# A change to a kernel

A Trainium2 kernel in raw Bass. Each change is traced through the code before it is run; then its result is given, and at the end why.

## The inputs

From the reference program:

~~~python
kernel_name = 'mk_macaron_d1_jaxref_r4_ee4b0e'
~~~

The reference program's inputs, by name, type and shape:

~~~text
L0_attn_x: float32 [1, 4096, 256]
L0_attn_mu_x: float32 [256]
L0_attn_W_x1: float32 [256, 160]
L0_attn_W_x2: float32 [256, 5, 32]
L0_attn_x_bias: float32 [5, 256]
L0_attn_W_r: float32 [256, 128]
L0_attn_W_w1: float32 [256, 64]
L0_attn_W_w2: float32 [64, 128]
L0_attn_b_w2: float32 [128]
L0_attn_W_k: float32 [256, 128]
L0_attn_W_v: float32 [256, 256]
L0_attn_W_g: float32 [256, 256]
L0_attn_u: float32 [16, 8]
L0_attn_gn_w: float32 [256]
L0_attn_gn_b: float32 [256]
L0_attn_W_o: float32 [256, 256]
L0_ffn_gate_w: float32 [15, 256]
L0_ffn_fc1_w: float32 [15, 512, 256]
L0_ffn_fc1_b: float32 [15, 512]
L0_ffn_geglu_mult: float32 [15, 256]
L0_ffn_fc2_w: float32 [15, 256, 256]
L0_ffn_fc2_b: float32 [15, 256]
L0_ffn_s_fc1_w: float32 [1024, 256]
L0_ffn_s_fc1_b: float32 [1024]
L0_ffn_s_geglu_mult: float32 [512]
L0_ffn_s_fc2_w: float32 [256, 512]
L0_ffn_s_fc2_b: float32 [256]
~~~

## The kernel

This version passes the check below. Parts that the changes do not touch are left out, as marked.

~~~python
import concourse.bass as bass
from concourse import mybir
from contextlib import ExitStack, contextmanager
FP32 = mybir.dt.float32
BF16 = mybir.dt.bfloat16
FP32R = mybir.dt.float32r
I32 = mybir.dt.int32
U32 = mybir.dt.uint32
ALU = mybir.AluOpType
ACT = mybir.ActivationFunctionType
AX = mybir.AxisListType.X
P = 128
T = 4096
D = 256
KD = D // P
# ... lines 16 to 18 left out
KF = F // P
FS = 512
KFS = FS // P
H = 16
DK = 8
DV = 16
# ... lines 25 to 28 left out
C = 512
NC = T // C
TC = C // P
# ... lines 32 to 37 stand in the diff
NBP = U * (NQ - 1) + 5 * WORDS
RW = D + 1 + E
GR = 8
# ... lines 41 to 43 left out
class Chain:
    def __init__(self, eng, sem):
        self.eng, self.sem, self.base, self.n = eng, sem, 0, 0
    def link(self, ins):
        self.n += 1
        ins.then_inc(self.sem, 1)
        self.eng.wait_ge(self.sem, self.base + self.n)
    @contextmanager
    def turns(self, i, count, per_turn):
        before = self.base + self.n
# ... lines 54 to 57 left out
def after(eng, sem, value):
    if not isinstance(value, int) or value > 0:
        eng.wait_ge(sem, value)
def bcast(ap, axis, n):
    ap = ap.unsqueeze(axis)
    shape = list(ap.shape)
    shape[axis] = n
    return ap.to_broadcast(shape)
def macaron_kernel(nc, x, mu_x, W_x1, W_x2, x_biasT, W_r, W_w1, W_w2, b_w2, W_k, W_v, W_g, u, gn_w, gn_b,
# ... lines 67 to 70 left out
    with ctx:
        def dram(name, shape, dt):
            return nc.dram_tensor(name, shape, dt, kind="Internal").ap()
        def sb(name, shape, dt=FP32, scope=ctx):
            return scope.enter_context(nc.sbuf_tensor(name, shape, dt))
        def ps(name, shape, dt=FP32, scope=ctx):
            return scope.enter_context(nc.psum_tensor(name, shape, dt))
# ... lines 78 to 89 left out
        ident = sb("ident", [P, P])
# ... lines 91 to 99 left out
        spare_row = sb("spare_row", [P, NB])
        turn_experts = sb("turn_experts", [1, NQ * WORDS], I32)
        def phase_experts(tag, x_src, sums):
# ... lines 103 to 110 stand in the diff
                return sem(f"{tag}r_{n}")
            s_w, s_gm, s_ws, s_ws2, s_iota, s_wfold, s_gate, s_copied = (
                s(n) for n in ("w", "gm", "ws", "ws2", "iota", "wfold", "gate", "copied"))
            s_cst, s_ident, s_braw, s_bpart, s_bout, s_bin = (
                s(n) for n in ("cst", "ident", "braw", "bpart", "bout", "bin"))
            s_x = [s(f"x{c}") for c in range(NC)]
            s_norma, s_normp = s("norma"), s("normp")
            s_st, s_sd, s_rs, s_tr, s_xT, s_sc, s_scsb, s_lg, s_lgsb = (
                s(n) for n in ("st", "sd", "rs", "tr", "xT", "sc", "scsb", "lg", "lgsb"))
            s_out, s_dve, s_hot, s_rank, s_exp, s_soft, s_pos, s_comb, s_scat = (
                s(n) for n in ("out", "dve", "hot", "rank", "exp", "soft", "pos", "comb", "scat"))
            s_h, s_ge, s_a, s_y, s_acc, s_whi, s_wlo, s_xhi, s_xlo, s_ahi, s_alo, s_fold = (
                s(n) for n in ("h", "ge", "a", "y", "acc", "whi", "wlo", "xhi", "xlo", "ahi", "alo", "fold"))
            s_w1, s_b1, s_routed, s_tail, s_ppos = (s(n) for n in ("w1", "b1", "routed", "tail", "ppos"))
            with ExitStack() as sc:
                def small(n, shape, dt=FP32):
                    return sb(f"{tag}_{n}", shape, dt, scope=sc)
                raw = KD * 2 * FS + KFS * D
                ws1 = w2[:, 0:KD * 2 * FS].rearrange("p (k f) -> p k f", k=KD)
# ... lines 130 to 169 left out
                st = [small(f"st{p}", [P, TC, 6]) for p in range(2)]
                mv = [small(f"mv{p}", [P, TC, 2]) for p in range(2)]
                sd = [small(f"sd{p}", [P, TC]) for p in range(2)]
                rs = [small(f"rs{p}", [P, TC]) for p in range(2)]
                nb = [small(f"nb{p}", [P, TC]) for p in range(2)]
                ph = [ps(f"{tag}_ph{q}", [P, 2, C], scope=sc) for q in range(2)]
                py = ps(f"{tag}_py", [P, TC, D], scope=sc)
# ... lines 177 to 207 left out
                def _(sp):
# ... lines 209 to 228 left out
                    if first:
                        sp.wait_ge(s_cst, 9)
                        for lo in range(0, RW, P):
                            hi = min(lo + P, RW)
                            sp.dma_start(xg_dram[NF * P:NB * P, lo:hi].rearrange("(b p) d -> p b d", p=P),
                                         bcast(ident[:, 0:hi - lo], 1, NB - NF)).then_inc(s_tail, 16)
# ... lines 235 to 240 left out
                        sp.dma_start(sums[1][0:T, :].rearrange("(p i) d -> p (i d)", p=P),
                                     x_src.rearrange("(p i) d -> p (i d)", p=P)).then_inc(s_copied, 16)
                    sp.wait_ge(s_wlo, 1)
                    sp.wait_ge(s_fold, KFS + 2)
# ... lines 245 to 263 left out
                def _(pool):
                    if first:
                        pool.memset(ident[:, :], 0.0).then_inc(s_ident, 1)
# ... lines 267 to 294 left out
                    for c in range(NC):
                        norm(c)
                        if c == 0:
# ... lines 298 to 314 left out
                            pool.wait_ge(s_iota, 9 if first else 5)
# ... lines 316 to 338 left out
                    pool.wait_ge(s_scat, 16 * (NT * TOPK + (3 if first else 0)))
                @block.vector
                def _(dve):
# ... lines 342 to 351 left out
                    def scales(c):
# ... lines 353 to 357 left out
                        dve.scalar_tensor_tensor(nb[p][:, :], mv[p][:, :, 0], -1.0, rs[p][:, :], ALU.mult,
                                                 ALU.mult).then_inc(s_rs, 1)
                    def find(c):
# ... lines 361 to 374 left out
                        dve.tensor_tensor(many[:, cs, :], rank[:, cs, :], hot[:, 2, cs, :], ALU.add).then_inc(s_hot, 1)
# ... lines 376 to 382 left out
                    def soften(n):
                        lo, hi = halves[n]
                        dve.tensor_tensor(tmp[:, lo:hi, :], logits[:, lo:hi, :], bcast(top[:, lo:hi, 0], 2, E),
                                          ALU.subtract).then_inc(s_soft, 1)
                    def shares(n):
# ... lines 388 to 396 left out
                        dve.scalar_tensor_tensor(xg[:, lo:hi, D + 1:RW], tmp[:, lo:hi, :], 0.5,
                                                 bcast(mass[:, lo:hi], 2, E), ALU.mult, ALU.mult).then_inc(s_comb, 1)
                    def count():
# ... lines 400 to 405 left out
                    def pads():
# ... lines 407 to 424 left out
                        dve.tensor_tensor(ppos[:, :], limit[:, :, 0], unused, ALU.add).then_inc(s_ppos, 1)
# ... lines 426 to 449 left out
                    def fill():
# ... lines 451 to 457 left out
                        dve.scalar_tensor_tensor(spare_row[:, :], filled[:, :], 1.0,
                                                 last_row[:, 0:1].to_broadcast([P, NB]), ALU.subtract,
                                                 ALU.mult).then_inc(s_routed, 1)
                    def fold_low():
                        dve.wait_ge(s_fold, KFS + 1)
                        dve.tensor_tensor(ws2s[:, 1, :, :], ws2[:, :, :], ws2s[:, 0, :, :].bitcast(FP32),
                                          ALU.subtract).then_inc(s_fold, 1)
                    def fold(lo, hi):
                        dve.wait_ge(s_gm, 16)
                        dve.wait_ge(s_w, 16 * E)
                        for n in range(lo, hi):
                            last = dve.tensor_scalar(w2[:, n * D:(n + 1) * D], w2[:, n * D:(n + 1) * D], gm[:, n:n + 1],
                                                     None, ALU.mult)
                        last.then_inc(s_wfold, 1)
                    def ws1_low():
                        dve.wait_ge(s_ws, 32)
                        dve.wait_ge(s_whi, 1)
                        dve.tensor_tensor(ws1s[:, 1, :, :], ws1[:, :, :], ws1s[:, 0, :, :].bitcast(FP32),
                                          ALU.subtract).then_inc(s_wlo, 1)
                    def x_low(c):
                        dve.wait_ge(s_xhi, c + 1)
                        dve.tensor_tensor(xTs[c % 2][:, 1, :, :], xT[c], xTs[c % 2][:, 0, :, :].bitcast(FP32),
                                          ALU.subtract).then_inc(s_xlo, 1)
                    def a_low(c, f):
                        dve.wait_ge(s_ahi, c * KFS + f + 1)
                        dve.tensor_tensor(aTs[:, 1, f, :], aT[f % 2][:, :], aTs[:, 0, f, :].bitcast(FP32),
                                          ALU.subtract).then_inc(s_alo, 1)
                    def turn(c, between=()):
                        for f in range(KFS):
                            dve.wait_ge(s_ge, c * KFS + f + 1)
                            after(dve, s_alo, c * KFS + f - 1)
# ... lines 489 to 502 stand in the diff
                            stats(c)
                        if 1 <= c <= NC:
# ... lines 505 to 507 left out
                        if c == 2 and first:
# ... lines 509 to 511 left out
                        if c == 8:
                            x_low(0)
# ... lines 514 to 516 left out
                    def positions():
                        count()
                        place(0)
                    def later():
                        if first:
# ... lines 522 to 540 left out
                def _(act):
# ... lines 542 to 551 left out
                    def turned(c):
                        act.wait_ge(s_tr, c + 1)
                        act.activation(xT[c], ph[c % 2][:, :, :], ACT.Copy).then_inc(s_xT, 1)
# ... lines 555 to 563 left out
                    def fold_high():
# ... lines 565 to 567 left out
                        act.wait_ge(s_fold, KFS)
# ... lines 569 to 573 left out
                    def halve(c):
                        act.wait_ge(s_y, c + 1)
                        after(act, s_out, 16 * c)
                        act.activation(xr[:, :, :], py[:, :, :], ACT.Copy, scale=0.5).then_inc(s_acc, 1)
                    def store(c):
                        act.wait_ge(s_acc, c + 1)
                        act.dma_start(sum_v[:, c * TC:(c + 1) * TC, :], xr[:, :, :]).then_inc(s_out, 16)
                    def x_high(c):
                        act.wait_ge(s_xT, c + 1)
                        after(act, s_h, (c - 1) * KFS)
                        act.activation(xTs[c % 2][:, 0, :, :], xT[c], ACT.Copy).then_inc(s_xhi, 1)
                    def a_high(c, f):
                        if f == 0:
                            after(act, s_y, c)
                        act.wait_ge(s_a, c * KFS + f + 1)
                        act.activation(aTs[:, 0, f, :], aT[f % 2][:, :], ACT.Copy).then_inc(s_ahi, 1)
                    def turn(c):
                        for f in range(KFS):
                            act.wait_ge(s_h, c * KFS + f + 1)
# ... lines 593 to 604 stand in the diff
                            store(c - 1)
                        if c == 0:
                            act.preload_act_table(ACT.Exp)
                            soft_part(1)
                            act.preload_act_table(ACT.Gelu)
                    if first:
                        act.wait_ge(s_cst, 1)
                    act.preload_act_table(ACT.Sqrt)
                    for c in range(NC + 4):
# ... lines 614 to 628 left out
                        if c == 5:
                            x_high(0)
# ... lines 631 to 635 left out
                    for c in range(NC):
                        turn(c)
# ... lines 638 to 644 stand in the diff
                        pe.wait_ge(s_norma, c + 1)
                        pe.wait_ge(s_normp, c + 1)
                        after(pe, s_xT, c - 1)
                        for k in range(KD):
                            for i in range(TC):
                                last = pe.transpose(ph[c % 2][:, k, i * P:(i + 1) * P],
                                                    xg[:, c * TC + i, k * P:(k + 1) * P], ident[:, :])
# ... lines 652 to 660 left out
                    def turn_s(c):
                        pe.wait_ge(s_scsb, c + 1)
                        after(pe, s_lgsb, c - 1)
                        pe.transpose(psL[c % 2], scT[c % 2], ident[:, :]).then_inc(s_lg, 1)
# ... lines 665 to 689 left out
                    def fc2(c):
                        if c == 0:
                            pe.wait_ge(s_fold, KFS + 2)
# ... lines 693 to 695 left out
                        pe.wait_ge(s_alo, (c + 1) * KFS)
# ... lines 697 to 715 left out
                    if first:
# ... lines 717 to 719 left out
                    for c in range(NC + 2):
# ... lines 721 to 725 left out
                            turn_s(c - 2)
                        if 4 <= c <= NC:
                            ranks(c - 4)
# ... lines 729 to 735 stand in the diff
            s_add = [s(f"add{q}") for q in range(2)]
            s_tr, s_xT, s_w1, s_h, s_ge, s_a, s_y, s_ysb, s_meta, s_share, s_total, s_b2, s_yb, s_ahi, s_alo, s_whi, s_wlo = (
                s(n) for n in ("tr", "xT", "w1", "h", "ge", "a", "y", "ysb", "meta", "share", "total", "b2", "yb", "ahi", "alo", "whi", "wlo"))
            with ExitStack() as sc:
# ... lines 740 to 750 left out
                ph = [ps(f"{tag}_eph{p}", [P, 2 * KF, P], scope=sc) for p in range(2)]
                py = [ps(f"{tag}_epy{p}", [P, D], scope=sc) for p in range(2)]
# ... lines 753 to 759 left out
                def at(h, q, ahead):
                    return h + (q + ahead) // U, (q + ahead) % U
# ... lines 762 to 769 left out
                def _(sp):
                    for b in range(NB):
# ... lines 772 to 775 left out
                        if b == 0:
                            sp.dma_start(b2[:, :], bcast(fc2_b.rearrange("e d -> (e d)"), 0, P)).then_inc(s_b2, 16)
                @block.gpsimd
                def _(pool):
# ... lines 780 to 785 stand in the diff
                            out=sums[b % 2][:, :], out_offset=bass.IndirectOffsetOnAxis(ap=sidx[b % R][:, 0:1], axis=0),
                            in_=y[b % R][:, :], in_offset=None, compute_op=ALU.add,
# ... lines 788 to 790 left out
                    if tag == "m2":
                        for n in range(4):
                            rows = slice(n * (T // 4), (n + 1) * (T // 4))
                            pool.dma_start(sums[0][rows, :].rearrange("(a r) d -> a (r d)", r=8),
                                           sums[1][rows, :].rearrange("(a r) d -> a (r d)", r=8),
                                           accum_op=ALU.add, max_dma_last_dim=8192).then_inc(s_total, 16)
                        pool.wait_ge(s_total, 64)
                @block.scalar
                def _(act):
                    def copy_w(h, q, e):
                        b = U * h + q
                        after(act, s_a, b - R + 1)
                        act.activation(w1s[q % R][:, :], w1[:, bass.ds(e * W1, W1)], ACT.Copy).then_inc(s_w1, 1)
                        act.wait_ge(s_in[q % R], 16 * (U // R * h + q // R + 1))
# ... lines 805 to 807 left out
                    def copy_x(h, q):
                        b = U * h + q
                        act.wait_ge(s_tr, b + 1)
                        act.activation(xT[q % 2][:, :, :], pT[q % 2][:, :, :], ACT.Copy).then_inc(s_xT, 1)
# ... lines 812 to 818 stand in the diff
                            last = act.activation(aT[q % 2][:, f, :], ph[q % 2][:, KF + f, :], ACT.Gelu,
                                                  bias=w1s[q % R][:, b1 + KF + f:b1 + KF + f + 1])
                        last.then_inc(s_ge, 1)
                    def a_high(h, q):
                        b = U * h + q
                        act.wait_ge(s_a, b + 1)
                        after(act, s_y, b - 1)
                        act.activation(aTs[q % 2][:, 0, :, :], aT[q % 2][:, :, :], ACT.Copy).then_inc(s_ahi, 1)
                    def w2_high(e):
                        act.activation(w2_of(w2s[0], e), w2_of(w2, e), ACT.Copy).then_inc(s_whi, 1)
                    def turn(h, first, last):
                        words = [word_of(act, h, 0)]
                        if first:
                            copy_w(0, 0, expert(act, words, 0))
                            copy_x(0, 0)
                        for q in range(U):
                            if not last or q + 1 < U:
                                copy_w(*at(h, q, 1), expert(act, words, q + 1))
# ... lines 837 to 843 stand in the diff
                                for e in range(2 * q, min(2 * q + 2, E)):
                                    w2_high(e)
                        if last:
                            a_high(h, U - 1)
                    turns(act, turn)
                @block.vector
                def _(dve):
                    def meta(h, q):
                        dve.wait_ge(s_in[q % R], 16 * (U // R * h + q // R + 1))
                        if not isinstance(h, int) or U * h + q >= R:
                            dve.wait_ge(s_add[(q - R) % 2], 16 * ((U // 2) * h + (q - R) // 2 + 1))
                        b = U * h + q
                        dve.scalar_tensor_tensor(sidx[q % R][:, :], xg[q % R][:, D:D + 1].bitcast(I32),
                                                 filled[:, bass.ds(b, 1)], spare_row[:, bass.ds(b, 1)], ALU.mult,
                                                 ALU.add).then_inc(s_meta, 1)
                    def product(h, q):
                        b = U * h + q
                        dve.wait_ge(s_ge, b + 1)
                        for f in range(KF):
                            last = dve.scalar_tensor_tensor(aT[q % 2][:, f, :], ph[q % 2][:, f, :],
                                                            w1s[q % R][:, b1 + f:b1 + f + 1], aT[q % 2][:, f, :],
                                                            ALU.add, ALU.mult)
# ... lines 866 to 872 stand in the diff
                        dve.wait_ge(s_whi, e + 1)
                        dve.tensor_tensor(w2_of(w2s[1], e), w2_of(w2, e), w2_of(w2s[0], e).bitcast(FP32),
                                          ALU.subtract).then_inc(s_wlo, 1)
                    def scale(h, q, e):
                        b = U * h + q
# ... lines 878 to 881 left out
                        dve.tensor_tensor(y[q % R][:, :], py[q % 2][:, :], b2[:, bass.ds(e * D, D)],
                                          ALU.add).then_inc(s_yb, 1)
                        dve.wait_ge(s_yb, b + 1)
                        dve.tensor_scalar(y[q % R][:, :], y[q % R][:, :], share[q % R][:, 0:1], None,
                                          ALU.mult).then_inc(s_ysb, 1)
                    def turn(h, first, last):
# ... lines 888 to 894 stand in the diff
                                words.append(word_of(dve, h, len(words)))
                            if not first or q >= 2:
                                scale(*at(h, q, -2), expert(dve, words, q - 2))
                            if first and q >= 1:
                                for e in range(2 * q - 2, min(2 * q, E)):
                                    w2_low(e)
                        if last:
                            a_low(h, U - 1)
                            for q in range(U - 2, U):
# ... lines 904 to 906 left out
                def _(pe):
                    def turn_x(h, q):
                        b = U * h + q
                        pe.wait_ge(s_in[q % R], 16 * (U // R * h + q // R + 1))
                        after(pe, s_xT, b - 1)
                        for k in range(KD):
                            last = pe.transpose(pT[q % 2][:, k, :], xg[q % R][:, k * P:(k + 1) * P], ident[:, :])
                        last.then_inc(s_tr, 1)
                    def fc1(h, q):
                        b = U * h + q
                        pe.wait_ge(s_w1, b + 1)
                        pe.wait_ge(s_xT, b + 1)
                        after(pe, s_a, b - 1)
                        for f in (2, 3, 0, 1):
                            for k in range(KD):
                                last = pe.matmul(ph[q % 2][:, f, :],
# ... lines 923 to 925 left out
                    def fc2_whole(h, q, e):
                        b = U * h + q
                        pe.wait_ge(s_a, b + 1)
                        after(pe, s_yb, b - 1)
                        for k in range(KF):
                            last = pe.matmul(py[q % 2][:, :], aT[q % 2][:, k, :],
                                             w2[:, bass.ds(e * (KF * D) + k * D, D)],
                                             start=k == 0, stop=k == KF - 1)
# ... lines 934 to 940 stand in the diff
                            last = pe.matmul(py[q % 2][:, :], aTs[q % 2][:, i, k, :],
                                             w2s[j][:, bass.ds(e * (KF * D) + k * D, D)],
                                             start=t == 0, stop=t == len(terms) - 1)
                        last.then_inc(s_y, 1)
                    def turn(h, first, last):
                        words = [word_of(pe, h, 0)]
                        for q in range(U):
                            if not last or q + 1 < U:
# ... lines 949 to 952 left out
                            if first and q >= 2:
                                fc2_whole(*at(h, q, -2), expert(pe, words, q - 2))
                            elif not first:
                                fc2(*at(h, q, -2), expert(pe, words, q - 2))
                        if first:
                            pe.wait_ge(s_whi, E)
                            pe.wait_ge(s_wlo, E)
                        if last:
                            for q in range(U - 2, U):
                                fc2(h, q, expert(pe, words, q))
                    turn_x(0, 0)
                    turns(pe, turn)
        def phase_attention():
            names = ("w", "cst", "xsum", "st", "sd", "rs", "nb", "y", "tr", "yc", "yT", "dl", "dm", "xx", "low", "lowT", "mu0", "mu1", "tm0", "tm1", "xi0", "xi1",
                     "rps", "kps", "vps", "w1p", "w2p", "gps", "ca", "rT", "kT", "rk", "cp", "cs", "v", "rep", "bo", "w1T", "ew",
                     "dec", "sg", "spread", "kv", "S", "P", "o", "oadd", "sq", "gv", "gsd", "gs", "z", "ztr",
                     "wo", "x2", "dve",
                     "oT", "otr", "on", "ga", "pre",
                     "l_sum", "o_x1", "l_x1", "o_x2")
            S = {n: sem(f"t_{n}") for n in names}
            with ExitStack() as sc:
# ... lines 974 to 984 left out
                wv, wg, wo = (t(n, [P, KD, D]) for n in ("wv", "wg", "wo"))
                wvm = t("wvm", [P, KD * H])
# ... lines 987 to 993 left out
                st = t("st", [P, TC, 6])
                mv = t("mv", [P, TC, 2])
                sd = t("sd", [P, TC])
                nm = t("nm", [P, TC])
                rs = t("rs", [P, TC])
                nb = t("nb", [P, TC])
# ... lines 1000 to 1028 left out
                psO = ps("t_psO", [P, KD, C], scope=sc)
                psV = [ps(f"t_psV{q}", [P, C], scope=sc) for q in range(2)]
# ... lines 1031 to 1050 left out
                def _(sp):
                    with nc.allow_non_contiguous_dma(reason="small per-channel vectors"):
# ... lines 1053 to 1069 left out
                        for dst, src in loads:
                            sp.dma_start(dst, src).then_inc(S["w"], 16)
# ... lines 1072 to 1097 left out
                def _(pool):
# ... lines 1099 to 1110 left out
                    def x_sum(n):
                        pool.wait_ge(S["l_sum"], 32 * (n + 1))
                        after(pool, S["y"], n)
# ... lines 1114 to 1127 stand in the diff
                            after(pool, S[("gps", "w1p")[i]], n)
                        else:
                            pool.wait_ge(S[("rps", "kps", "vps")[i - 2]], n + 1)
                        pool.tensor_tensor(xi[i % 2][:, k, :], tm[:, k, :], yT[:, k, 1:C + 1],
                                           ALU.add).then_inc(S[("xi0", "xi1")[k]], 1)
                    def bonus(n):
# ... lines 1134 to 1136 left out
                        pool.tensor_tensor(rk[:, :], rT[n % 2][:, :], kT[n % 2][:, :], ALU.mult).then_inc(S["rk"], 1)
                    def weigh(n):
# ... lines 1139 to 1141 left out
                        pool.tensor_tensor(bo[n % 2][:, :, :].rearrange("p i (h v) -> p (i h) v", v=DV),
                                           vs[n % 2][:, :, :].rearrange("p i (h v) -> p (i h) v", v=DV),
                                           bcast(cs[:, :], 2, DV), ALU.mult).then_inc(S["bo"], 1)
                    def read(n, v):
# ... lines 1146 to 1150 left out
                        pool.tensor_tensor(Pr[v % 8][:, :], St[:, v, 0:C], rT[n % 2][:, :], ALU.mult).then_inc(S["P"], 1)
                    def normalised(n):
                        pool.wait_ge(S["gs"], n + 1)
                        o_h = o[:, :, :].rearrange("p i (h v) -> p (i h) v", v=DV)
                        pool.tensor_tensor(o_h, o_h, bcast(gs[:, :], 2, DV), ALU.mult).then_inc(S["on"], 1)
                    def gated(n):
# ... lines 1157 to 1159 left out
                        pool.tensor_tensor(zT[:, :, :], oT[:, :, :], sg[n % 2][:, :, :], ALU.mult).then_inc(S["z"], 1)
# ... lines 1161 to 1196 left out
                def _(dve):
                    ch = Chain(dve, S["dve"])
                    o2_h = o2[:, :, :].rearrange("p i (h v) -> p (i h) v", v=DV)
                    def stats(src, st, mv, done):
                        for i in range(TC):
                            last = dve.bn_stats(st[:, i, :], src[:, i, :])
                        ch.link(last)
                        dve.memset(pad[:, 0:1], 0.0)
                        for i in range(TC):
                            last = dve.bn_aggr(mv[:, i, :], st[:, i, :])
                        last.then_inc(done, 1)
# ... lines 1208 to 1217 stand in the diff
                        dve.tensor_tensor(dl[:, :, :], yT[:, :, 0:C], yT[:, :, 1:C + 1], ALU.subtract).then_inc(S["dl"], 1)
                    def shifted(n):
                        dve.wait_ge(S["dm"], n + 1)
                        dve.tensor_tensor(xx[:, :, :], xx[:, :, :], yT[:, :, 1:C + 1], ALU.add).then_inc(S["xx"], 1)
                    def mix(n, i, k):
# ... lines 1223 to 1227 left out
                        dve.scalar_tensor_tensor(tm[:, k, :], psA[:, at, :], xb[:, k, order[i]:order[i] + 1],
                                                 dl[:, k, :], ALU.add, ALU.mult).then_inc(S[("tm0", "tm1")[k]], 1)
                    def recur(n, v):
# ... lines 1231 to 1234 left out
                        dve.tensor_tensor(psV[v % 2][:, :], psV[v % 2][:, :], kT[n % 2][:, :],
                                          ALU.mult).then_inc(S["kv"], 1)
# ... lines 1237 to 1239 left out
                        dve.tensor_tensor_scan(St[:, v, 1:C + 1], dec[n % 2][:, :], psV[v % 2][:, :], St[:, v, 0:1],
                                               ALU.mult, ALU.add).then_inc(S["S"], 1)
                    def collect(n):
# ... lines 1243 to 1245 left out
                        dve.tensor_tensor(*(q.rearrange(f"p i ({w}) -> p i h v", h=H)
                                            for q, w in ((o[:, :, :], "h v"), (by_tok(0), "v h"),
                                                         (bo[n % 2][:, :, :], "h v"))),
                                          ALU.add).then_inc(S["oadd"], 1)
                    def variance(n):
                        dve.wait_ge(S["sq"], n + 1)
                        dve.tensor_reduce(gv[:, :], o2_h, AX, ALU.add).then_inc(S["gv"], 1)
# ... lines 1253 to 1256 left out
                    def residual(n):
                        dve.wait_ge(S["wo"], n + 1)
                        dve.wait_ge(S["l_x1"], 16 * (n + 1))
                        dve.tensor_tensor(xr[:, :, :], by_tok(2), xr[:, :, :], ALU.add).then_inc(S["x2"], 1)
                    def body(it):
# ... lines 1262 to 1290 left out
                        do(mix, it + 1, 0, 1)
                        do(recur, it, 5)
# ... lines 1293 to 1303 stand in the diff
                def _(act):
                    table = [None]
# ... lines 1306 to 1309 left out
                    def copy(dst, src, done):
                        act.activation(dst, src, ACT.Copy).then_inc(done, 1)
                    def scaled(dst, src, nb, rs, done):
                        for i in range(TC):
                            last = act.activation(dst[:, i, :], src[:, i, :], ACT.Identity, bias=nb[:, i:i + 1],
                                                  scale=rs[:, i:i + 1])
                        last.then_inc(done, 1)
                    def deviation(n):
                        load(ACT.Sqrt)
                        act.wait_ge(S["st"], n + 1)
                        after(act, S["nb"], n)
                        act.activation(nm[:, :], mv[:, :, 0], ACT.Copy, scale=-1.0)
                        act.activation(sd[:, :], mv[:, :, 1], ACT.Sqrt, bias=eps[:, 0:1]).then_inc(S["sd"], 1)
                    def norm(n):
                        act.wait_ge(S["nb"], n + 1)
# ... lines 1325 to 1401 left out
                    def head_deviation(n):
                        load(ACT.Sqrt)
                        act.wait_ge(S["gv"], n + 1)
                        act.activation(gv[:, :], gv[:, :], ACT.Sqrt, bias=eps[:, 0:1],
                                       scale=1.0 / DV).then_inc(S["gsd"], 1)
# ... lines 1407 to 1457 left out
                def _(pe):
                    def turn(dst, src):
                        for k in range(KD):
                            for i in range(TC):
                                last = pe.transpose(dst[:, k, i * P:(i + 1) * P], src[:, i, k * P:(k + 1) * P],
                                                    ident[:, :])
                        return last
                    def project(dst, w, src):
                        for k in range(KD):
                            last = pe.matmul(dst, w(k), src(k), start=k == 0, stop=k == KD - 1)
                        return last
                    def by_token(dst, w, src):
                        for i in range(TC):
                            last = project(dst[:, i, :], lambda k: src[:, k, i * P:(i + 1) * P], lambda k: w[:, k, :])
                        return last
                    def mixed_in(n, i):
# ... lines 1474 to 1481 stand in the diff
                        pe.wait_ge(S["y"], n + 1)
                        if n >= 3:
                            pe.wait_ge(S["ga"], n - 2)
# ... lines 1485 to 1490 stand in the diff
                        project(psA[:, 0, :], lambda k: wx1[:, k, 0:P], lambda k: xx[:, k, :])
                        project(psA[0:LR, 0 + 1, :], lambda k: wx1[:, k, P:P + LR],
                                lambda k: xx[:, k, :]).then_inc(S["low"], 1)
                    def mus(n, i, k):
# ... lines 1495 to 1499 left out
                        if (i, k) == (0, 1):
                            if n >= 3:
                                pe.wait_ge(S["x2"], n - 2)
                            elif n >= 1:
                                pe.wait_ge(S["ew"], n)
                        if (i, k) == (1, 0):
                            if n >= 3:
                                pe.wait_ge(S["x2"], n - 2)
                            elif n >= 1:
# ... lines 1509 to 1552 left out
                    def value(n):
# ... lines 1554 to 1556 left out
                        by_token(by_tok(0), wv, x_v).then_inc(S["vps"], 1)
# ... lines 1558 to 1606 left out
                    def turn_sums(n):
# ... lines 1608 to 1610 left out
                        elif n + 2 < NC:
                            pe.wait_ge(S["yT"], n + 3)
                        elif n >= 1:
# ... lines 1614 to 1616 left out
                        elif n + 2 < NC:
                            pe.wait_ge(S["lowT"], n + 3)
                        elif n + 2 < NC:
                            pe.wait_ge(S["yT"], n + 3)
                        elif n >= 1:
                            pe.wait_ge(S["ga"], n)
                        for k in range(KD):
                            for i in range(TC):
                                last = pe.transpose(by_tok(0)[:, i, k * P:(k + 1) * P],
# ... lines 1626 to 1631 stand in the diff
                        elif n + 2 < NC:
                            pe.wait_ge(S["kT"], n + 3)
                        elif n + 2 < NC:
                            pe.wait_ge(S["rT"], n + 3)
                        elif n + 1 < NC:
# ... lines 1637 to 1641 left out
                        elif n + 2 < NC:
                            pe.wait_ge(S["tm1"], 5 * n + 14)
                        elif n + 2 < NC:
                            pe.wait_ge(S["tm1"], 5 * n + 12)
                        elif n + 1 < NC:
                            pe.wait_ge(S["sg"], n + 2)
# ... lines 1648 to 1653 stand in the diff
                            pe.wait_ge(S["tm0"], 5 * n + 15)
                        elif n + 2 < NC:
                            pe.wait_ge(S["tm0"], 5 * n + 14)
                        elif n + 1 < NC:
                            pe.wait_ge(S["cs"], n + 2)
                        elif n + 2 < NC:
                            pe.wait_ge(S["tm0"], 5 * n + 12)
                        elif n >= 1:
# ... lines 1662 to 1664 left out
                        elif n + 2 < NC:
                            pe.wait_ge(S["w1T"], n + 3)
                        elif n + 2 < NC:
                            pe.wait_ge(S["tm1"], 5 * n + 15)
                        elif n + 2 < NC:
                            pe.wait_ge(S["tm1"], 5 * n + 13)
                        elif n + 2 < NC:
# ... lines 1672 to 1755 left out
~~~

## The check

Each version is built for the chip and then run in the instruction-level simulator with its race detector on. The run must end, and the outputs must be finite and agree with the reference within bounds. A version can fail by a data race, a semaphore race, a deadlock, NaN or inf, wrong values, a read of memory that it has not written, or a refusal by the build. The simulator fills memory that was never written with NaN and refuses most reads of bytes that still belong to an earlier tile.

## Change 1, to the kernel above

~~~diff
--- before.py
+++ after.py
@@ -32,6 +32,7 @@
 NF = T * TOPK // P
 NB = NF + E - 1
 U = 10
+WHOLE = U - 2
 NQ = NB // U
 R = 5
 WORDS = 3
@@ -103,8 +104,8 @@
             with ExitStack() as we:
                 w1 = sb(f"{tag}_w1", [P, E * W1], scope=we)
                 w2 = sb(f"{tag}_w2", [P, E * KF * D], scope=we)
-                route(tag, x_src, w1, w2, sums)
-                experts(tag, w1, w2, sums)
+                s_out = route(tag, x_src, w1, w2, sums)
+                experts(tag, w1, w2, sums, s_out)
         def route(tag, x_src, w1, w2, sums):
             first = tag == "m1"
             def s(n):
@@ -489,14 +490,16 @@
                             dve.scalar_tensor_tensor(
                                 aT[f % 2][:, :], ph[f % 2][:, 0, :], bs1[:, f:f + 1], ge[:, f % 2, :],
                                 ALU.add, ALU.mult).then_inc(s_a, 1)
-                            if f:
+                            if f > 1:
                                 a_low(c, f - 1)
-                            elif c:
+                            elif f == 0 and c:
                                 a_low(c - 1, KFS - 1)
                             if f < len(between):
                                 between[f]()
-                            if f == 1 and c + 1 < NC:
-                                x_low(c + 1)
+                            if f == 1:
+                                if c + 1 < NC:
+                                    x_low(c + 1)
+                                a_low(c, 0)
                     ch.link(dve.memset(one_e[:, :], 1.0))
                     for c in range(NC + 4):
                         if c < NC:
@@ -593,12 +596,12 @@
                             after(act, s_a, c * KFS + f - 1)
                             act.activation(ge[:, f % 2, :], ph[f % 2][:, 1, :], ACT.Gelu,
                                            bias=bs1[:, KFS + f:KFS + f + 1]).then_inc(s_ge, 1)
+                            if f == 1 and c + 1 < NC:
+                                x_high(c + 1)
                             if f:
                                 a_high(c, f - 1)
                             elif c:
                                 a_high(c - 1, KFS - 1)
-                            if f == 1 and c + 1 < NC:
-                                x_high(c + 1)
                             if f == 2 and c:
                                 halve(c - 1)
                         if c:
@@ -638,7 +641,6 @@
                     a_high(NC - 1, KFS - 1)
                     halve(NC - 1)
                     store(NC - 1)
-                    act.wait_ge(s_out, 16 * NC)
                 @block.tensor
                 def _(pe):
                     def turn_x(c):
@@ -729,7 +731,8 @@
                     for c in range(NC):
                         turn(c)
                     fc2(NC - 1)
-        def experts(tag, w1, w2, sums):
+            return s_out
+        def experts(tag, w1, w2, sums, s_out):
             def s(n):
                 return sem(f"{tag}e_{n}")
             s_in = [s(f"in{q}") for q in range(R)]
@@ -780,6 +783,8 @@
                     for b in range(NB):
                         pool.wait_ge(s_meta, b + 1)
                         pool.wait_ge(s_ysb, b + 1)
+                        if b == 0:
+                            pool.wait_ge(s_out, 16 * NC)
                         after(pool, s_add[b % 2], 16 * (b // 2))
                         whole = sums[b % 2].shape[0] > T
                         pool.indirect_dma_start(
@@ -812,7 +817,7 @@
                     def gelu(h, q):
                         b = U * h + q
                         act.wait_ge(s_h, b + 1)
-                        after(act, s_alo, b - 1)
+                        after(act, s_alo, b - 1 - WHOLE)
                         if isinstance(h, int) and h == 0:
                             after(act, s_y, b - 1)
                         for f in range(KF):
@@ -837,7 +842,7 @@
                                 copy_x(*at(h, q, 1))
                             if q in (1, 6):
                                 words.append(word_of(act, h, len(words)))
-                            if not first or q >= 1:
+                            if not first or q >= U - 1:
                                 a_high(*at(h, q, -1))
                             gelu(h, q)
                             if first:
@@ -866,7 +871,7 @@
                         last.then_inc(s_a, 1)
                     def a_low(h, q):
                         b = U * h + q
-                        dve.wait_ge(s_ahi, b + 1)
+                        dve.wait_ge(s_ahi, b + 1 - WHOLE)
                         dve.tensor_tensor(aTs[q % 2][:, 1, :, :], aT[q % 2][:, :, :], aTs[q % 2][:, 0, :, :].bitcast(FP32),
                                           ALU.subtract).then_inc(s_alo, 1)
                     def w2_low(e):
@@ -888,7 +893,7 @@
                         words = [word_of(dve, h, 0)]
                         for q in range(U):
                             meta(h, q)
-                            if not first or q >= 1:
+                            if not first or q >= U - 1:
                                 a_low(*at(h, q, -1))
                             product(h, q)
                             if q in (1, 6):
@@ -934,7 +939,7 @@
                         last.then_inc(s_y, 1)
                     def fc2(h, q, e):
                         b = U * h + q
-                        pe.wait_ge(s_alo, b + 1)
+                        pe.wait_ge(s_alo, b + 1 - WHOLE)
                         after(pe, s_yb, b - 1)
                         terms = [(i, j, k) for k in range(KF) for i, j in ((0, 0), (0, 1), (1, 0))]
                         for t, (i, j, k) in enumerate(terms):
@@ -1114,14 +1119,14 @@
                         after(pool, S["o_x1"], 16 * n)
                         pool.tensor_tensor(x1[:, :, :], parts[0][:, :, :], parts[1][:, :, :],
                                            ALU.add).then_inc(S["xsum"], 1)
+                    def offset(n):
+                        pool.wait_ge(S["rs"], n + 1)
+                        after(pool, S["y"], n)
+                        pool.tensor_tensor(nb[:, :], nm[:, :], rs[:, :], ALU.mult).then_inc(S["nb"], 1)
                         if n == 0:
                             pool.wait_ge(S["w"], 16 * 16)
                             pool.tensor_scalar(uhead[:, :], headsum[:, HS:HS + P], uk[:, 0:1], None,
                                                ALU.mult).then_inc(S["cst"], 1)
-                    def offset(n):
-                        pool.wait_ge(S["rs"], n + 1)
-                        after(pool, S["y"], n)
-                        pool.tensor_tensor(nb[:, :], nm[:, :], rs[:, :], ALU.mult).then_inc(S["nb"], 1)
                     def mixed(n, i, k):
                         pool.wait_ge(S[("tm0", "tm1")[k]], 5 * n + i + 1)
                         if i < 2:
@@ -1208,10 +1213,18 @@
                     def moments(n):
                         dve.wait_ge(S["xsum"], n + 1)
                         stats(x1, st, mv, S["st"])
+                    def centre_wv():
+                        dve.wait_ge(S["w"], 16 * 16)
+                        wv_h = wv[:, :, :].rearrange("p k (h v) -> p (k h) v", v=DV)
+                        ch.link(dve.tensor_reduce(wvm[:, :], wv_h, AX, ALU.add))
+                        ch.link(dve.tensor_scalar(wvm[:, :], wvm[:, :], 1.0 / DV, None, ALU.mult))
+                        dve.tensor_tensor(wv_h, wv_h, bcast(wvm[:, :], 2, DV), ALU.subtract).then_inc(S["pre"], 1)
                     def scale(n):
                         dve.wait_ge(S["sd"], n + 1)
                         after(dve, S["y"], n)
                         dve.reciprocal(rs[:, :], sd[:, :]).then_inc(S["rs"], 1)
+                        if n == 0:
+                            centre_wv()
                     def shift(n):
                         dve.wait_ge(S["yT"], n + 1)
                         after(dve, S["dm"], n)
@@ -1293,11 +1306,6 @@
                         do(mix, it + 1, 1, 0)
                         do(recur, it, 6)
                         do(variance, it - 1)
-                    dve.wait_ge(S["w"], 16 * 16)
-                    wv_h = wv[:, :, :].rearrange("p k (h v) -> p (k h) v", v=DV)
-                    ch.link(dve.tensor_reduce(wvm[:, :], wv_h, AX, ALU.add))
-                    ch.link(dve.tensor_scalar(wvm[:, :], wvm[:, :], 1.0 / DV, None, ALU.mult))
-                    dve.tensor_tensor(wv_h, wv_h, bcast(wvm[:, :], 2, DV), ALU.subtract).then_inc(S["pre"], 1)
                     for it in steps:
                         body(it)
                 @block.scalar
@@ -1474,8 +1482,13 @@
                         pe.wait_ge(S["xi0"], 5 * n + i + 1)
                         pe.wait_ge(S["xi1"], 5 * n + i + 1)
                         return xi[i % 2]
+                    def warm(dst, count):
+                        for _ in range(count):
+                            pe.transpose(dst, ident[:, :], ident[:, :])
                     def turn_y(n):
                         if n == 0:
+                            pe.wait_ge(S["st"], 1)
+                            warm(psO[:, 0, 0:P], 24)
                             pe.wait_ge(S["cst"], 7)
                             pe.wait_ge(S["w"], 16 * 16)
                             pe.wait_ge(S["pre"], 1)
@@ -1485,6 +1498,8 @@
                         elif n >= 1:
                             pe.wait_ge(S["v"], n)
                         turn(whole(0), y).then_inc(S["tr"], 1)
+                        if n == 0:
+                            warm(psO[:, 0, 0:P], 24)
                     def low_rank(n):
                         pe.wait_ge(S["xx"], n + 1)
                         pe.wait_ge(S["yT"], n + 1)
@@ -1626,6 +1641,9 @@
                                                     oT[:, k, i * P:(i + 1) * P], ident[:, :])
                         last.then_inc(S["otr"], 1)
                     def turn_o(n):
+                        if n == NC - 1:
+                            pe.wait_ge(S["S"], 16 * NC)
+                            warm(psV[0][:, 0:P], 24)
                         pe.wait_ge(S["on"], n + 1)
                         if n + 2 < NC:
                             pe.wait_ge(S["v"], n + 3)
@@ -1648,6 +1666,8 @@
                         else:
                             pe.wait_ge(S["oadd"], n + 1)
                         turn(whole(0), o).then_inc(S["ztr"], 1)
+                        if n == NC - 1:
+                            warm(psV[0][:, 0:P], 18)
                     def output(n):
                         pe.wait_ge(S["z"], n + 1)
                         if n + 2 < NC:
~~~

### Trace

1. Hunks in order.
- `WHOLE = U - 2` = 8 is added.
- `route` returns `s_out`, and `experts` receives it.
- Route DVE `turn`: `a_low(c, 0)` moves after `between[1]` and `x_low(c + 1)` (aTs, xTs, `s_alo`, `s_xlo`).
- Route ACT `turn`: `x_high(c + 1)` goes before `a_high(c, 0)`.
- ACT loses its closing `act.wait_ge(s_out, 16 * NC)`.
- Experts' pool gains that wait at b == 0.
- Experts: `s_alo` and `s_ahi` values are lowered by 8, and `a_high`/`a_low` are skipped for the first blocks.
- Attention pool: the `uhead` product moves from `x_sum(0)` to `offset(0)` (`cst`).
- Attention DVE: `centre_wv` moves from before the loop into `scale(0)` (wv, wvm, `pre`, Chain).
- Attention PE: `warm` transposes into `psO[:, 0, 0:P]` and `psV[0][:, 0:P]`, with new waits on `st` and `S`.

2. Route DVE order, KFS = 4. For c = 0 the a_low calls are f=1: (0,0), f=2: (0,1), f=3: (0,2). For c = 1 they are f=0: (0,3), f=1: (1,0), and so on. After the last turn (7,3) remains, as before. The issue sequence of `s_alo` is unchanged, so `c * KFS + f + 1` still names the right increment. Does product f = 2 overwrite aT[0] too early? It waits `after(dve, s_alo, c * KFS + f - 1)`, which is c*4+1, the increment of `a_low(c, 0)`, issued earlier on the same queue. The wait can be met.

3. Route ACT order: at f = 1, gelu, then `x_high(c+1)` (waits xT c+2 and `s_h` ≥ c*4), then `a_high(c,0)` (waits `s_y` ≥ c, `s_a` ≥ c*4+1). The DVE side asks for `s_xhi` c+2 and then `s_ahi` c*4+1, the same order. Could it circle? `s_y` ≥ c needs `fc2(c-1)`, which needs alo c*4, given by `a_low(c-1,3)` at f = 0. That precedes f = 1 on DVE, so no cycle follows. The xTs slot (c+1)%2 was last read in chunk c-1, whose matmuls `s_h` ≥ c*4 covers. The bodies passed as `between` are partly omitted; the printed `fold_low` waits only on `s_fold`, and no printed ACT line waits on `s_alo`.

4. Removed ACT wait. It protected two things: the DRAM rows `sum_v`, and the SBUF tile `xr` that the last store reads. For DRAM, the first scatter into sums sits on pool behind `pool.wait_ge(s_out, 16 * NC)`, and later scatters follow on that queue, so the rows are ordered. `s_out` counts one store per c, 16 each: 8*16 = 16*NC, and m2 uses a semaphore named for its own tag.

5. Is `xr` still being read while an experts tile at the same bytes is written? `halve(7)` waits `s_out` ≥ 112, so only the last store can be in flight at the end of route. A DMA's completion is known only through its semaphore, as the Trainium skill's DMA page states, and the experts' loads in sp and ACT's `copy_w` show no `s_out` wait. If xr lies in the route scope and experts tiles reach its bytes, that is a race. The declaration of `xr` and both layouts are left out, so an overlap is neither shown nor excluded. This stays open.

6. Experts counts, U = 10. PE in the first turn runs `fc2_whole` for q ≥ 2 on b = 0..7, eight blocks. ACT now calls `a_high` first at q = 9, b = 8, and DVE calls `a_low` at q = 9, b = 8. `a_low(8)` waits ahi ≥ 1, and `fc2(8)` waits alo ≥ 1. Block 9 is handled at h = 1, q = 0 with 2. The last block, NB-1, waits NB-8, the number of calls made. All agree.

7. aT reuse without a_low: gelu(b) overwrites aT[b%2], last read for b-2. For b = 2..9 in h = 0, `after(act, s_y, b - 1)` waits for `fc2_whole(b-2)`. For b = 10, `s_alo` ≥ 10-1-8 = 1, which is `a_low(8)`; that one waited for `a_high(8)`, and `fc2(8)` reads aTs, not aT. For b = 11 the value is 2. In loop turns the value stays positive. The hole is closed.

8. aTs and start-up: `a_high(8)` waits `s_a` ≥ 9 and `s_y` ≥ 7. PE issues `fc2_whole(6)` at q = 8, which depends on neither. `fc2(8)` falls in h = 1 after PE's `s_whi` and `s_wlo` ≥ E waits. DVE's lost `s_ahi` waits leave `product` with `s_ge` ≥ b+1, and that completion is later on ACT than the w1s copy it needs.

9. Attention pool: `offset(0)` waits `rs` ≥ 1, makes nb, then `uhead` after `w` ≥ 256. PE waits `cst` ≥ 7 in `turn_y(0)`. The chain to `rs` is xsum, st, sd, rs, with no PE step, so the printed lines hold no cycle. Would `deviation(0)` need `cst`? Its printed body waits on `st` and `nb` only; other `cst` waits are omitted.

10. `centre_wv` runs after reciprocal(0). Each wvm step passes through `ch.link`, whose count is taken in program order, so stats' earlier link is counted and the values match. The final subtract raises `pre`, which PE waits for before projecting. Nothing visible on DVE before `scale(0)` needs `pre`.

11. `warm` at n = 0: ident was written in the m1 phase. Destination and sources are fp32, a legal transpose into PSUM. psO has no printed reader this early. On TensorE matmuls complete in program order, as the Trainium skill's TensorE page says, so later psO writes follow. `whole(0)` is defined out of sight.

12. `warm` at n = NC-1 into psV[0]: `S["S"]` ≥ 16*8 means every scan raised its count (16 v per n), so all DVE reads of psV have finished. The PE work feeding those scans precedes `on` for the last chunk, so the wait is satisfiable. The second 18 transposes come later on the same queue and no scan remains.

13. Weighing: the experts counts, moved products and warm-ups all close on printed lines. The riskiest new access is the last store's read of `xr` beside experts' writes; its DRAM side is closed by `pool.wait_ge(s_out, 16 * NC)`, while the SBUF side rests on unseen placement. With no fault shown, the forecast is a pass, with a data race at `xr` as the main alternative.

Verdict before the run: it passes the check (chance of passing: 63 in 100).

### Result

The version failed with a data race.

~~~text
RaceCondition: Single-core race (core 0)
WRITE(m1_ew2s1) without proper synchronization with prior op READ(m1_xr) that updates m1r_out to 128, but this WRITE only waited on m1r_out >= 112. The prior op is SDMA packets on HWDGE queue of Activation (qActDynamicHW) engines 0,1,2,3,4,5,6,7,8,9,10,11,12,13,14,15 (#7 on engine 0).
Prior Instruction I-1473 : ACT DMACopy wait:S[m1r_acc]>=8 out=[dt.float32@sum0_scratch_set+917504:[[256, 128], [32768, 4], [1, 256]]] in=[dt.float32@m1_xr_set:[[1024, 128], [256, 4], [1, 256]]] queue=qActDynamicHW mode=Copy oob_is_err=True cce_op=AluOpType.bypass single_packet=False ant_dge_precooked=True  update:S[m1r_out]+=16
Current Instruction I-4788 : DVE TensorTensor wait:S[m1e_whi]>=4 out=[dt.float32r@m1_ew2s1_set+1536:[[7680, 128], [1, 512]]] in=[dt.float32@m1_w2_set+1536:[[7680, 128], [1, 512]], dt.float32@m1_ew2s0_set+1536:[[7680, 128], [1, 512]]] op=AluOpType.subtract  update:S[m1e_wlo]++1
~~~

## Trying a fix

Step 5 left this open: `m1_xr` shares bytes with `m1_ew2s1`. I-1473 is `store(7)`, completing at 128; `halve(7)` passes only 112 on. I-4788, offset 1536, is `w2_low(3)`. Blocks 0 to 2 passed, so all 1024 elements of `xr` lie in this tile; its writer must wait.

~~~diff
--- before.py
+++ after.py
@@ -876,4 +876,6 @@
                                           ALU.subtract).then_inc(s_alo, 1)
                     def w2_low(e):
+                        if e == 0:
+                            dve.wait_ge(s_out, 16 * NC)
                         dve.wait_ge(s_whi, e + 1)
                         dve.tensor_tensor(w2_of(w2s[1], e), w2_of(w2, e), w2_of(w2s[0], e).bitcast(FP32),
~~~

`w2_low(0)` precedes every other write of `w2s[1]` on the DVE queue, so one wait for 128 covers both phases. ACT issued all eight stores in `route`, needing nothing from `experts`, so the wait can be met, and the later scatter keeps its own. The remaining risk is a hidden second fault: the attention warm-ups rest on the unseen definition of `whole(0)`, and the moved `cst` increment on unseen waits. A pass is likelier. Chance of passing: 82 in 100.

The patched version passed the check.

The run confirms that no race on `m1_xr` remains and that the new wait can be met; the patched version was not run on a chip. The patch cures the fault and keeps the moved wait on pool. The wait stands before `w2_low(0)`, while the race was at `w2_low(3)`, so blocks 0 to 2 are held as well. A wait for the same count on ACT before `w2_high(3)` would also reach `w2_low(3)`, through `s_whi`; that version was not run. The attention hunks were not tested alone.

## Why change 1 failed

The rule, in the message and on the Trainium skill's DMA page, is that only the full semaphore count shows a DMA done. Before the change `act.wait_ge(s_out, 16 * NC)` ended route's ACT program, and `w2_high` carried that count to `w2_low` through `s_whi`. The wait on pool at `b == 0` orders only the scatters: DVE first waits on `s_add` in `meta` at block R = 5, and `w2_low(3)` comes at q = 2. The same hazard exists on a chip: a store delayed long enough would send overwritten bytes to DRAM. How often that would happen was not measured.

The trace in hindsight. Step 5 asked the right question, "Is `xr` still being read while an experts tile at the same bytes is written?", then left it open, and step 13 turned that into "With no fault shown, the forecast is a pass". It looked only at sp loads and `copy_w`; `w2_low` and `w2_high` were never tried as writers. Printed code shows that route and experts each open their own `ExitStack` scope. It also shows that `w2s[0]` and `w2s[1]` are indexed like the whole of `w2`, so large new tiles take space after route's scope closes, and that on the failing version's printed lines of experts only pool waits on `s_out`. Those facts made reuse of the freed bytes the likely case.

Step 4 was right: it named both things the removed wait protected, and closed the DRAM one. Step 3's "no printed ACT line waits on `s_alo`" is about route's `s_alo` and holds; experts' `gelu` waits on a separate semaphore that experts creates under the same name. The counts in steps 6 and 7 hold.

To carry over. When a DMA's completion wait moves to another engine in the next phase, check the SBUF tile the DMA reads as well as its DRAM rows: each compute engine that first writes tiles placed on the freed bytes must know the DMA complete, here by that wait, directly or through its semaphore chain.
